# DLRM tower: five small tables looked up by one-hot matmul, a triple-row pair layout, and re-allotted PSUM tensors

A Trainium2 kernel in raw Bass, reviewed for correctness before it was run.

## The reference

~~~python
import numpy as np
import jax
import jax.numpy as jnp
def _softmax(x, axis=-1):
    return jax.nn.softmax(x, axis=axis)
def _gelu(x):
    return jax.nn.gelu(x, approximate=True)
def _silu(x):
    return jax.nn.silu(x)
def _sigmoid(x):
    return jax.nn.sigmoid(x)
def _layernorm(x, axis=-1, eps=1e-05):
    m = jnp.mean(x, axis=axis, keepdims=True)
    v = jnp.var(x, axis=axis, keepdims=True)
    return (x - m) / jnp.sqrt(v + eps)
def _scatter_add(tgt, idx, src, axis=0):
    return tgt.at[idx].add(src)
def _segment_sum(src, seg, n):
    return jax.ops.segment_sum(src, seg, n)
kernel_name = 'mk_dlrm_tower_d1_rec_r8_c88e78'
def setup_inputs(seed: int=0):
    np.random.seed(seed)
    _w = jnp.asarray
    def _rec_inputs():
        import jax
        import jax.numpy as jnp
        _tk = jax.random.key(seed)
        ids = jnp.stack([jax.random.randint(jax.random.fold_in(_tk, 200 + f), (2048,), 0, v, jnp.int32) for f, v in enumerate([1250, 1000, 125000, 1250, 1250, 1250, 12500, 1000, 12500, 12500, 1250, 1000, 12500, 1250, 1250, 1250, 1000, 1250, 1000, 1000, 12500, 1000, 1250, 1000, 1250, 1000])], axis=1)
        tbl_0 = 0.05 * jax.random.normal(jax.random.fold_in(_tk, 500 + 0), (1250, 128), jnp.float32)
        tbl_1 = 0.05 * jax.random.normal(jax.random.fold_in(_tk, 500 + 1), (1000, 128), jnp.float32)
        tbl_2 = 0.05 * jax.random.normal(jax.random.fold_in(_tk, 500 + 2), (125000, 128), jnp.float32)
        tbl_3 = 0.05 * jax.random.normal(jax.random.fold_in(_tk, 500 + 3), (1250, 128), jnp.float32)
        tbl_4 = 0.05 * jax.random.normal(jax.random.fold_in(_tk, 500 + 4), (1250, 128), jnp.float32)
        tbl_5 = 0.05 * jax.random.normal(jax.random.fold_in(_tk, 500 + 5), (1250, 128), jnp.float32)
        tbl_6 = 0.05 * jax.random.normal(jax.random.fold_in(_tk, 500 + 6), (12500, 128), jnp.float32)
        tbl_7 = 0.05 * jax.random.normal(jax.random.fold_in(_tk, 500 + 7), (1000, 128), jnp.float32)
        tbl_8 = 0.05 * jax.random.normal(jax.random.fold_in(_tk, 500 + 8), (12500, 128), jnp.float32)
        tbl_9 = 0.05 * jax.random.normal(jax.random.fold_in(_tk, 500 + 9), (12500, 128), jnp.float32)
        tbl_10 = 0.05 * jax.random.normal(jax.random.fold_in(_tk, 500 + 10), (1250, 128), jnp.float32)
        tbl_11 = 0.05 * jax.random.normal(jax.random.fold_in(_tk, 500 + 11), (1000, 128), jnp.float32)
        tbl_12 = 0.05 * jax.random.normal(jax.random.fold_in(_tk, 500 + 12), (12500, 128), jnp.float32)
        tbl_13 = 0.05 * jax.random.normal(jax.random.fold_in(_tk, 500 + 13), (1250, 128), jnp.float32)
        tbl_14 = 0.05 * jax.random.normal(jax.random.fold_in(_tk, 500 + 14), (1250, 128), jnp.float32)
        tbl_15 = 0.05 * jax.random.normal(jax.random.fold_in(_tk, 500 + 15), (1250, 128), jnp.float32)
        tbl_16 = 0.05 * jax.random.normal(jax.random.fold_in(_tk, 500 + 16), (1000, 128), jnp.float32)
        tbl_17 = 0.05 * jax.random.normal(jax.random.fold_in(_tk, 500 + 17), (1250, 128), jnp.float32)
        tbl_18 = 0.05 * jax.random.normal(jax.random.fold_in(_tk, 500 + 18), (1000, 128), jnp.float32)
        tbl_19 = 0.05 * jax.random.normal(jax.random.fold_in(_tk, 500 + 19), (1000, 128), jnp.float32)
        tbl_20 = 0.05 * jax.random.normal(jax.random.fold_in(_tk, 500 + 20), (12500, 128), jnp.float32)
        tbl_21 = 0.05 * jax.random.normal(jax.random.fold_in(_tk, 500 + 21), (1000, 128), jnp.float32)
        tbl_22 = 0.05 * jax.random.normal(jax.random.fold_in(_tk, 500 + 22), (1250, 128), jnp.float32)
        tbl_23 = 0.05 * jax.random.normal(jax.random.fold_in(_tk, 500 + 23), (1000, 128), jnp.float32)
        tbl_24 = 0.05 * jax.random.normal(jax.random.fold_in(_tk, 500 + 24), (1250, 128), jnp.float32)
        tbl_25 = 0.05 * jax.random.normal(jax.random.fold_in(_tk, 500 + 25), (1000, 128), jnp.float32)
        _rk = jax.random.fold_in(_tk, 7)
        r_bottom_output = -0.000520686 + 1.00062 * jax.random.normal(jax.random.fold_in(_rk, 101), (2048, 128), jnp.float32)
        W_top1 = 0.0456912 * jax.random.normal(jax.random.fold_in(_tk, 801), (479, 512), jnp.float32)
        W_top2 = 0.0441942 * jax.random.normal(jax.random.fold_in(_tk, 802), (512, 256), jnp.float32)
        W_top3 = 0.0625 * jax.random.normal(jax.random.fold_in(_tk, 803), (256, 1), jnp.float32)
        b_top1 = jnp.zeros((512,), jnp.float32)
        b_top2 = jnp.zeros((256,), jnp.float32)
        return (r_bottom_output, ids, tbl_0, tbl_1, tbl_2, tbl_3, tbl_4, tbl_5, tbl_6, tbl_7, tbl_8, tbl_9, tbl_10, tbl_11, tbl_12, tbl_13, tbl_14, tbl_15, tbl_16, tbl_17, tbl_18, tbl_19, tbl_20, tbl_21, tbl_22, tbl_23, tbl_24, tbl_25, W_top1, b_top1, W_top2, b_top2, W_top3)
    r_bottom_output, ids, tbl_0, tbl_1, tbl_2, tbl_3, tbl_4, tbl_5, tbl_6, tbl_7, tbl_8, tbl_9, tbl_10, tbl_11, tbl_12, tbl_13, tbl_14, tbl_15, tbl_16, tbl_17, tbl_18, tbl_19, tbl_20, tbl_21, tbl_22, tbl_23, tbl_24, tbl_25, W_top1, b_top1, W_top2, b_top2, W_top3 = _rec_inputs()
    def _L0_rec_setup():
        import jax, jax.numpy as jnp
        import numpy as np
        NUM_FEATURES = 27
        _TRIU_I, _TRIU_J = np.triu_indices(NUM_FEATURES, k=1)
        key = jax.random.key(seed)
        k1, k2 = jax.random.split(key)
        bottom_output = jax.random.normal(k1, (2048, 128), dtype=jnp.float32)
        embeddings = jax.random.normal(k2, (2048, 26, 128), dtype=jnp.float32)
        return {'bottom_output': bottom_output, 'embeddings': embeddings}
    _L0_rec_all = _L0_rec_setup()
    _L0_rec_in = {k: v for k, v in _L0_rec_all.items() if k in ()}
    del _L0_rec_all
    return {'r_bottom_output': r_bottom_output, 'ids': ids, 'tbl_0': tbl_0, 'tbl_1': tbl_1, 'tbl_2': tbl_2, 'tbl_3': tbl_3, 'tbl_4': tbl_4, 'tbl_5': tbl_5, 'tbl_6': tbl_6, 'tbl_7': tbl_7, 'tbl_8': tbl_8, 'tbl_9': tbl_9, 'tbl_10': tbl_10, 'tbl_11': tbl_11, 'tbl_12': tbl_12, 'tbl_13': tbl_13, 'tbl_14': tbl_14, 'tbl_15': tbl_15, 'tbl_16': tbl_16, 'tbl_17': tbl_17, 'tbl_18': tbl_18, 'tbl_19': tbl_19, 'tbl_20': tbl_20, 'tbl_21': tbl_21, 'tbl_22': tbl_22, 'tbl_23': tbl_23, 'tbl_24': tbl_24, 'tbl_25': tbl_25, 'W_top1': W_top1, 'b_top1': b_top1, 'W_top2': W_top2, 'b_top2': b_top2, 'W_top3': W_top3}
def reference(r_bottom_output, ids, tbl_0, tbl_1, tbl_2, tbl_3, tbl_4, tbl_5, tbl_6, tbl_7, tbl_8, tbl_9, tbl_10, tbl_11, tbl_12, tbl_13, tbl_14, tbl_15, tbl_16, tbl_17, tbl_18, tbl_19, tbl_20, tbl_21, tbl_22, tbl_23, tbl_24, tbl_25, W_top1, b_top1, W_top2, b_top2, W_top3):
    import jax
    import jax.numpy as jnp
    def _L0_rec_ref(bottom_output, embeddings):
        import jax, jax.numpy as jnp
        import numpy as np
        NUM_FEATURES = 27
        _TRIU_I, _TRIU_J = np.triu_indices(NUM_FEATURES, k=1)
        all_emb = jnp.concatenate([bottom_output[:, None, :], embeddings], axis=1)
        gram = jnp.einsum('bfd,bgd->bfg', all_emb, all_emb)
        return gram[:, _TRIU_I, _TRIU_J]
    e = jnp.stack([tbl_0[ids[:, 0]], tbl_1[ids[:, 1]], tbl_2[ids[:, 2]], tbl_3[ids[:, 3]], tbl_4[ids[:, 4]], tbl_5[ids[:, 5]], tbl_6[ids[:, 6]], tbl_7[ids[:, 7]], tbl_8[ids[:, 8]], tbl_9[ids[:, 9]], tbl_10[ids[:, 10]], tbl_11[ids[:, 11]], tbl_12[ids[:, 12]], tbl_13[ids[:, 13]], tbl_14[ids[:, 14]], tbl_15[ids[:, 15]], tbl_16[ids[:, 16]], tbl_17[ids[:, 17]], tbl_18[ids[:, 18]], tbl_19[ids[:, 19]], tbl_20[ids[:, 20]], tbl_21[ids[:, 21]], tbl_22[ids[:, 22]], tbl_23[ids[:, 23]], tbl_24[ids[:, 24]], tbl_25[ids[:, 25]]], axis=1)
    z = _L0_rec_ref(r_bottom_output, e)
    z = z.reshape(z.shape[0], -1)
    h = jnp.concatenate([z, r_bottom_output], axis=1)
    h = jnp.maximum(h @ W_top1 + b_top1, 0.0)
    h = jnp.maximum(h @ W_top2 + b_top2, 0.0)
    y = h @ W_top3
    return y
_drawn_inputs = setup_inputs
def setup_inputs(seed=0):
    import zlib
    import numpy as np
    out = dict(_drawn_inputs(seed))
    spreads = {'b_top1': (0.0, 0.1), 'b_top2': (0.0, 0.1)}
    factors = {}
    for name, (base, spread) in spreads.items():
        noise = np.random.default_rng([zlib.crc32(name.encode()), seed]).standard_normal(out[name].shape)
        drawn = base * np.exp(spread * noise) if base else spread * noise
        out[name] = jnp.asarray(drawn.astype(out[name].dtype))
    for name, factor in factors.items():
        out[name] = (out[name] * factor).astype(out[name].dtype)
    return out
~~~

## The kernel before

This version passed the check below.

~~~python
from contextlib import ExitStack
import numpy as np
import concourse.bass as bass
from concourse import mybir
ACT = mybir.ActivationFunctionType
ALU = mybir.AluOpType
F32 = mybir.dt.float32
I32 = mybir.dt.int32
P = 128
NUM_TABLES = 26
F = NUM_TABLES + 1
GROUP = 4
GROUPS = [list(range(a, min(a + GROUP, F))) for a in range(1, F, GROUP)]
NG = len(GROUPS)
QUAD = 32
NQUAD = P // QUAD
HALVES = 2
PER_QUAD = P // HALVES // NQUAD
PAIR = 2 * P
def pair_rows():
    pieces, row = [], 0
    for f in range(F - 1):
        g = f + 1
        while g < F:
            n = min(F - g, P - row % P)
            pieces.append((f, g, row // P, row % P, n))
            g += n
            row += n
    return pieces, row
PIECES, NPAIRS = pair_rows()
ZCHUNKS = -(-NPAIRS // P)
def tower(nc, bottomT, ids, tables, W1, b1, W2, b2, W3, out):
    B = bottomT.shape[1]
    TILES = B // P
    NPAIR_TILES = B // PAIR
    H1, H2 = W1.shape[1], W2.shape[1]
    M1, M2 = H1 // P, H2 // P
    chunk_rows = [min(P, NPAIRS - P * c) for c in range(ZCHUNKS)] + [P]
    chunk_first = [P * c for c in range(ZCHUNKS)] + [NPAIRS]
    PACKED = 16 * len(PIECES)
    with ExitStack() as ctx:
        def sb(name, shape, dt=F32):
            return ctx.enter_context(nc.sbuf_tensor(name, shape, dt))
        def sem(name):
            return ctx.enter_context(nc.semaphore(name))
        identity = sb("identity", [P, P])
        ids_all = sb("ids_all", [P, TILES + 1, NUM_TABLES], I32)
        ids_now = [sb(f"ids_now{p}", [P, NUM_TABLES], I32) for p in range(2)]
        rows = [sb(f"rows{p}", [P, F, P]) for p in range(2)]
        embT = [sb(f"embT{p}", [P, P, F]) for p in range(2)]
        bottom = sb("bottom", [P, B])
        gram = sb("gram", [F, F, PAIR])
        z = sb("z", [P, ZCHUNKS, PAIR])
        w1 = sb("w1", [P, ZCHUNKS + 1, H1])
        w2 = sb("w2", [P, M1, H2])
        w3 = sb("w3", [P, M2])
        bias1 = sb("bias1", [P, M1])
        bias2 = sb("bias2", [P, M2])
        h1 = sb("h1", [P, M1, PAIR])
        h2 = sb("h2", [P, M2, PAIR])
        y = sb("y", [1, PAIR])
        turned = [ctx.enter_context(nc.psum_tensor(f"turned{b}", [P, GROUP, P], F32)) for b in range(2)]
        gram_ps = [ctx.enter_context(nc.psum_tensor(f"gram_ps{h}", [P, PER_QUAD, F], F32)) for h in range(HALVES)]
        h1_ps = [ctx.enter_context(nc.psum_tensor(f"h1_ps{b}", [P, 512], F32)) for b in range(2)]
        h2_ps = [ctx.enter_context(nc.psum_tensor(f"h2_ps{b}", [P, 512], F32)) for b in range(2)]
        y_ps = h1_ps[0][0:1, 0:PAIR]
        ids_loaded = sem("ids_loaded")
        bottom_loaded = sem("bottom_loaded")
        weights_loaded = sem("weights_loaded")
        identity_zero = sem("identity_zero")
        identity_ready = sem("identity_ready")
        pad_ready = sem("pad_ready")
        ids_staged = sem("ids_staged")
        tile_begun = sem("tile_begun")
        gathered = [[sem(f"gathered{p}_{g}") for g in range(NG)] for p in range(2)]
        group_turned = sem("group_turned")
        group_placed = sem("group_placed")
        bottom_placed = sem("bottom_placed")
        gram_done = sem("gram_done")
        gram_moved = sem("gram_moved")
        z_packed = sem("z_packed")
        h1_done = sem("h1_done")
        h1_ready = sem("h1_ready")
        h2_done = sem("h2_done")
        h2_ready = sem("h2_ready")
        y_done = sem("y_done")
        y_ready = sem("y_ready")
        y_stored = sem("y_stored")
        WEIGHT_LOADS = len(chunk_rows) + 4
        block = ctx.enter_context(nc.Block())
        @block.sync
        def _(sp):
            sp.dma_start(ids_all[:, 0:TILES, :], ids.rearrange("(t p) f -> p t f", p=P)).then_inc(ids_loaded, 16)
            sp.dma_start(bottom[:], bottomT).then_inc(bottom_loaded, 16)
            def pack(i, first):
                if not first:
                    sp.wait_ge(h1_done, M1 * i)
                    sp.wait_ge(ids_loaded, 16)
                sp.wait_ge(gram_moved, 2 * HALVES * (i + 1))
                for f, g, chunk, row, n in PIECES:
                    sp.dma_start(z[row:row + n, chunk, :], gram[g:g + n, f, :]).then_inc(z_packed, 16)
            pack(0, True)
            with sp.Fori(1, NPAIR_TILES) as i:
                pack(i, False)
        @block.gpsimd
        def _(pool):
            pool.memset(identity[:], 0.0).then_inc(identity_zero, 1)
            pool.wait_ge(identity_zero, 1)
            pool.affine_select(out=identity[:], in_=identity[:], compare_op=ALU.not_equal, fill=1.0, base=0,
                               pattern=[[-1, P]], channel_multiplier=1).then_inc(identity_ready, 1)
            def gather(i, p, first):
                if not first:
                    pool.wait_ge(group_turned, NG * (2 * i + p - 1))
                pool.wait_ge(ids_staged, 2 * i + p + 1)
                pool.sem_inc(tile_begun, 1)
                for g, features in enumerate(GROUPS):
                    for f in features:
                        pool.indirect_dma_start(
                            rows[p][:, f, :], None, tables[f - 1],
                            bass.IndirectOffsetOnAxis(ap=ids_now[p][:, f - 1:f], axis=0),
                        ).then_inc(gathered[p][g], 16)
            for p in range(2):
                gather(0, p, True)
            with pool.Fori(1, NPAIR_TILES) as i:
                for p in range(2):
                    gather(i, p, False)
        @block.tensor
        def _(pe):
            def turn(i, p, first):
                for g, features in enumerate(GROUPS):
                    b = (NG * p + g) % 2
                    pe.wait_ge(gathered[p][g], 16 * len(features) * (i + 1))
                    if not (first and NG * p + g < 2):
                        pe.wait_ge(group_placed, NG * (2 * i + p) + g - 1)
                    for k, f in enumerate(features):
                        mm = pe.transpose(turned[b][:, k, :], rows[p][:, f, :], identity[:])
                    mm.then_inc(group_turned, 1)
            def grams(i, p, first):
                pe.wait_ge(group_placed, NG * (2 * i + p + 1))
                pe.wait_ge(bottom_placed, 2 * i + p + 1)
                for h in range(HALVES):
                    if not (first and p == 0):
                        pe.wait_ge(gram_moved, HALVES * (2 * i + p - 1) + h + 1)
                    for q in range(PER_QUAD):
                        for c in range(NQUAD):
                            e = embT[p][:, (h * NQUAD + c) * PER_QUAD + q, :]
                            mm = pe.matmul(gram_ps[h][QUAD * c:QUAD * c + F, q, :], e, e, start=True, stop=True)
                    mm.then_inc(gram_done, 1)
            def mlp(j, first):
                pe.wait_ge(z_packed, PACKED * (j + 1))
                for m in range(M1):
                    if m == 0 and not first:
                        pe.wait_ge(y_ready, j)
                    if m >= 2:
                        pe.wait_ge(h1_ready, M1 * j + m - 1)
                    for k, n in enumerate(chunk_rows):
                        x = z[0:n, k, :] if k < ZCHUNKS else bottom[:, bass.ds(PAIR * j, PAIR)]
                        mm = pe.matmul(h1_ps[m % 2][:, 0:PAIR], w1[0:n, k, P * m:P * m + P], x,
                                       start=(k == 0), stop=(k == ZCHUNKS))
                    mm.then_inc(h1_done, 1)
                for m in range(M2):
                    for k in range(M1):
                        if m == 0:
                            pe.wait_ge(h1_ready, M1 * j + k + 1)
                        mm = pe.matmul(h2_ps[m % 2][:, 0:PAIR], w2[:, k, P * m:P * m + P], h1[:, k, :],
                                       start=(k == 0), stop=(k == M1 - 1))
                    mm.then_inc(h2_done, 1)
                for k in range(M2):
                    pe.wait_ge(h2_ready, M2 * j + k + 1)
                    mm = pe.matmul(y_ps, w3[:, k:k + 1], h2[:, k, :], start=(k == 0), stop=(k == M2 - 1))
                mm.then_inc(y_done, 1)
            pe.wait_ge(identity_ready, 1)
            for p in range(2):
                turn(0, p, True)
                grams(0, p, True)
            pe.wait_ge(weights_loaded, 16 * WEIGHT_LOADS)
            pe.wait_ge(bottom_loaded, 16)
            turn(1, 0, False)
            grams(1, 0, False)
            mlp(0, True)
            turn(1, 1, False)
            grams(1, 1, False)
            with pe.Fori(2, NPAIR_TILES) as i:
                turn(i, 0, False)
                grams(i, 0, False)
                mlp(i - 1, False)
                turn(i, 1, False)
                grams(i, 1, False)
            mlp(NPAIR_TILES - 1, False)
        @block.vector
        def _(dve):
            def stage_ids(t, slot):
                dve.tensor_copy(ids_now[slot][:], ids_all[:, bass.ds(t, 1), :].rearrange("p a f -> p (a f)")).then_inc(ids_staged, 1)
            def place(i, p, first):
                if not first:
                    dve.wait_ge(gram_done, HALVES * (2 * i + p - 1))
                dve.tensor_copy(embT[p][:, :, 0], bottom[:, bass.ds(P * (2 * i + p), P)]).then_inc(bottom_placed, 1)
                for g, features in enumerate(GROUPS):
                    n = len(features)
                    dve.wait_ge(group_turned, NG * (2 * i + p) + g + 1)
                    dve.tensor_copy(embT[p][:, :, features[0]:features[0] + n],
                                    turned[(NG * p + g) % 2][:, 0:n, :].rearrange("p f s -> p s f"),
                                    ).then_inc(group_placed, 1)
            dve.memset(ids_all[:, TILES, :], 0).then_inc(pad_ready, 1)
            dve.wait_ge(ids_loaded, 16)
            stage_ids(0, 0)
            dve.wait_ge(bottom_loaded, 16)
            dve.wait_ge(pad_ready, 1)
            stage_ids(1, 1)
            place(0, 0, True)
            stage_ids(2, 0)
            place(0, 1, True)
            with dve.Fori(1, NPAIR_TILES) as i:
                stage_ids(2 * i + 1, 1)
                place(i, 0, False)
                stage_ids(2 * i + 2, 0)
                place(i, 1, False)
        @block.scalar
        def _(act):
            for k, n in enumerate(chunk_rows):
                act.dma_start(w1[0:n, k, :], W1[chunk_first[k]:chunk_first[k] + n, :]).then_inc(weights_loaded, 16)
            act.dma_start(w2[:], W2.rearrange("(k p) n -> p k n", p=P)).then_inc(weights_loaded, 16)
            for tile, dram in ((w3, W3), (bias1, b1), (bias2, b2)):
                act.dma_start(tile[:], dram).then_inc(weights_loaded, 16)
            def move_gram(i, p, first):
                if p == 0 and not first:
                    act.wait_ge(z_packed, PACKED * i)
                for h in range(HALVES):
                    act.wait_ge(gram_done, HALVES * (2 * i + p) + h + 1)
                    for c in range(NQUAD):
                        s = P * p + (h * NQUAD + c) * PER_QUAD
                        ins = act.copy(gram[:, :, s:s + PER_QUAD],
                                       gram_ps[h][QUAD * c:QUAD * c + F, :, :].rearrange("f s g -> f g s"))
                    ins.then_inc(gram_moved, 1)
            def mlp(j, first):
                for m in range(M1):
                    act.wait_ge(h1_done, M1 * j + m + 1)
                    if m == 0 and not first:
                        act.wait_ge(h2_done, M2 * j)
                    act.activation(h1[:, m, :], h1_ps[m % 2][:, 0:PAIR], ACT.Relu, bias=bias1[:, m:m + 1]).then_inc(h1_ready, 1)
                for m in range(M2):
                    act.wait_ge(h2_done, M2 * j + m + 1)
                    if m == 0 and not first:
                        act.wait_ge(y_done, j)
                    act.activation(h2[:, m, :], h2_ps[m % 2][:, 0:PAIR], ACT.Relu, bias=bias2[:, m:m + 1]).then_inc(h2_ready, 1)
                act.wait_ge(y_done, j + 1)
                if not first:
                    act.wait_ge(y_stored, 16 * j)
                act.copy(y[:], y_ps).then_inc(y_ready, 1)
                act.wait_ge(y_ready, j + 1)
                act.dma_start(out[:, bass.ds(PAIR * j, PAIR)], y[:]).then_inc(y_stored, 16)
            for p in range(2):
                move_gram(0, p, True)
            act.wait_ge(weights_loaded, 16 * WEIGHT_LOADS)
            move_gram(1, 0, False)
            mlp(0, True)
            move_gram(1, 1, False)
            with act.Fori(2, NPAIR_TILES) as i:
                move_gram(i, 0, False)
                mlp(i - 1, False)
                move_gram(i, 1, False)
            mlp(NPAIR_TILES - 1, False)
            act.wait_ge(y_stored, 16 * NPAIR_TILES)
def kernel(**inputs):
    import concourse.bacc as bacc
    from concourse.bass_utils import run_bass_kernel_spmd
    nc = bacc.Bacc("TRN2", target_bir_lowering=False, num_devices=1)
    arrays = {}
    def dram(name, a):
        arrays[name] = np.ascontiguousarray(a)
        return nc.dram_tensor(name, arrays[name].shape, mybir.dt.from_np(arrays[name].dtype), kind="ExternalInput").ap()
    bottomT = dram("bottomT", np.asarray(inputs["r_bottom_output"]).T)
    ids = dram("ids", inputs["ids"])
    tables = [dram(f"tbl_{n}", inputs[f"tbl_{n}"]) for n in range(NUM_TABLES)]
    W1 = dram("W1", inputs["W_top1"])
    b1 = dram("b1", np.asarray(inputs["b_top1"]).reshape(-1, P).T)
    W2 = dram("W2", inputs["W_top2"])
    b2 = dram("b2", np.asarray(inputs["b_top2"]).reshape(-1, P).T)
    W3 = dram("W3", np.asarray(inputs["W_top3"]).reshape(-1, P).T)
    B = arrays["ids"].shape[0]
    out = nc.dram_tensor("out", (1, B), F32, kind="ExternalOutput").ap()
    tower(nc, bottomT, ids, tables, W1, b1, W2, b2, W3, out)
    r = run_bass_kernel_spmd(nc, [arrays], core_ids=[0])
    return np.asarray(r.results[0]["out"]).reshape(B, 1)
~~~

## The change

The gathers of five of the 26 features, all from 1000-row tables, are replaced by on-chip lookups. Each table is split into three bf16 parts, and a one-hot matrix built from the ids selects rows through the tensor engine. The pair features are packed three at a time, so nine DMAs per pair of tiles replace the many small ones, with zero rows in `w1` covering the unused slots. To make room in PSUM for the lookups, both MLP layers and the output now share two `mlp_ps` tensors.

~~~diff
--- before.py
+++ after.py
@@ -4,41 +4,54 @@
 from concourse import mybir
 ACT = mybir.ActivationFunctionType
 ALU = mybir.AluOpType
 F32 = mybir.dt.float32
+BF16 = mybir.dt.bfloat16
 I32 = mybir.dt.int32
 P = 128
 NUM_TABLES = 26
 F = NUM_TABLES + 1
+LOOKED_UP = (17, 20, 22, 24, 26)
+GATHERED = [f for f in range(1, F) if f not in LOOKED_UP]
 GROUP = 4
-GROUPS = [list(range(a, min(a + GROUP, F))) for a in range(1, F, GROUP)]
+PARTS = 3
+def evenly_spaced(features, most):
+    runs = []
+    for f in features:
+        run = runs[-1] if runs else []
+        if run and len(run) < most and (len(run) == 1 or f - run[-1] == run[-1] - run[-2]):
+            run.append(f)
+        else:
+            runs.append([f])
+    return runs
+GROUPS = evenly_spaced(GATHERED, GROUP)
 NG = len(GROUPS)
+NL = len(LOOKED_UP)
 QUAD = 32
 NQUAD = P // QUAD
 HALVES = 2
 PER_QUAD = P // HALVES // NQUAD
 PAIR = 2 * P
-def pair_rows():
-    pieces, row = [], 0
-    for f in range(F - 1):
-        g = f + 1
-        while g < F:
-            n = min(F - g, P - row % P)
-            pieces.append((f, g, row // P, row % P, n))
-            g += n
-            row += n
-    return pieces, row
-PIECES, NPAIRS = pair_rows()
-ZCHUNKS = -(-NPAIRS // P)
-def tower(nc, bottomT, ids, tables, W1, b1, W2, b2, W3, out):
+CHUNKS = 3
+TRIPLES = []
+ZROWS = 0
+for t in range(0, F - 1, CHUNKS):
+    TRIPLES.append((t, t + 1, ZROWS, F - 1 - t))
+    ZROWS += F - 1 - t
+assert ZROWS <= P
+def tower(nc, bottomT, ids, ids_rows, tables, W1, b1, W2, b2, W3, out):
     B = bottomT.shape[1]
     TILES = B // P
     NPAIR_TILES = B // PAIR
     H1, H2 = W1.shape[1], W2.shape[1]
     M1, M2 = H1 // P, H2 // P
-    chunk_rows = [min(P, NPAIRS - P * c) for c in range(ZCHUNKS)] + [P]
-    chunk_first = [P * c for c in range(ZCHUNKS)] + [NPAIRS]
-    PACKED = 16 * len(PIECES)
+    chunk_rows = [ZROWS] * CHUNKS + [P]
+    NPAIRS = F * (F - 1) // 2
+    V = tables[LOOKED_UP[0] - 1].shape[0]
+    VCHUNKS = -(-V // P)
+    VROWS = V // VCHUNKS
+    assert VROWS * VCHUNKS == V and all(tables[f - 1].shape[0] == V for f in LOOKED_UP)
+    PACKED = 16 * len(TRIPLES)
     with ExitStack() as ctx:
         def sb(name, shape, dt=F32):
             return ctx.enter_context(nc.sbuf_tensor(name, shape, dt))
         def sem(name):
@@ -46,13 +59,19 @@
         identity = sb("identity", [P, P])
         ids_all = sb("ids_all", [P, TILES + 1, NUM_TABLES], I32)
         ids_now = [sb(f"ids_now{p}", [P, NUM_TABLES], I32) for p in range(2)]
         rows = [sb(f"rows{p}", [P, F, P]) for p in range(2)]
-        embT = [sb(f"embT{p}", [P, P, F]) for p in range(2)]
+        embT = sb("embT", [P, PAIR, F])
+        row_number_i = sb("row_number_i", [P, VCHUNKS], I32)
+        row_number = sb("row_number", [P, VCHUNKS])
+        ids_wide = sb("ids_wide", [P, NL, B], I32)
+        onehot = [sb(f"onehot{b}", [P, VCHUNKS, PAIR], BF16) for b in range(2)]
+        small = [sb(f"small{b}", [P, VCHUNKS, P]) for b in range(2)]
+        parts = sb("parts", [P, NL, PARTS, VCHUNKS, P], BF16)
         bottom = sb("bottom", [P, B])
         gram = sb("gram", [F, F, PAIR])
-        z = sb("z", [P, ZCHUNKS, PAIR])
-        w1 = sb("w1", [P, ZCHUNKS + 1, H1])
+        z = sb("z", [P, CHUNKS, PAIR])
+        w1 = sb("w1", [P, CHUNKS + 1, H1])
         w2 = sb("w2", [P, M1, H2])
         w3 = sb("w3", [P, M2])
         bias1 = sb("bias1", [P, M1])
         bias2 = sb("bias2", [P, M2])
@@ -60,11 +79,11 @@
         h2 = sb("h2", [P, M2, PAIR])
         y = sb("y", [1, PAIR])
         turned = [ctx.enter_context(nc.psum_tensor(f"turned{b}", [P, GROUP, P], F32)) for b in range(2)]
         gram_ps = [ctx.enter_context(nc.psum_tensor(f"gram_ps{h}", [P, PER_QUAD, F], F32)) for h in range(HALVES)]
-        h1_ps = [ctx.enter_context(nc.psum_tensor(f"h1_ps{b}", [P, 512], F32)) for b in range(2)]
-        h2_ps = [ctx.enter_context(nc.psum_tensor(f"h2_ps{b}", [P, 512], F32)) for b in range(2)]
-        y_ps = h1_ps[0][0:1, 0:PAIR]
+        looked_ps = [ctx.enter_context(nc.psum_tensor(f"looked_ps{b}", [P, 512], F32)) for b in range(2)]
+        mlp_ps = [ctx.enter_context(nc.psum_tensor(f"mlp_ps{b}", [P, 512], F32)) for b in range(2)]
+        y_ps = mlp_ps[0][0:1, 0:PAIR]
         ids_loaded = sem("ids_loaded")
         bottom_loaded = sem("bottom_loaded")
         weights_loaded = sem("weights_loaded")
         identity_zero = sem("identity_zero")
@@ -75,8 +94,17 @@
         gathered = [[sem(f"gathered{p}_{g}") for g in range(NG)] for p in range(2)]
         group_turned = sem("group_turned")
         group_placed = sem("group_placed")
         bottom_placed = sem("bottom_placed")
+        wide_loaded = sem("wide_loaded")
+        numbers_made = sem("numbers_made")
+        numbers_ready = sem("numbers_ready")
+        small_loaded = [sem(f"small_loaded{b}") for b in range(2)]
+        part_done = sem("part_done")
+        onehot_built = sem("onehot_built")
+        looked_up = sem("looked_up")
+        lookup_placed = sem("lookup_placed")
+        w1_zero = sem("w1_zero")
         gram_done = sem("gram_done")
         gram_moved = sem("gram_moved")
         z_packed = sem("z_packed")
         h1_done = sem("h1_done")
@@ -85,21 +113,36 @@
         h2_ready = sem("h2_ready")
         y_done = sem("y_done")
         y_ready = sem("y_ready")
         y_stored = sem("y_stored")
-        WEIGHT_LOADS = len(chunk_rows) + 4
+        WEIGHT_LOADS = F - 1 + 1 + 4
+        PART_STEPS = 2 * PARTS - 1
+        def uses_before(i, n):
+            if n >= 2:
+                return NL * i + n - 1
+            return NL * i - (NL - n) % 2
         block = ctx.enter_context(nc.Block())
         @block.sync
         def _(sp):
             sp.dma_start(ids_all[:, 0:TILES, :], ids.rearrange("(t p) f -> p t f", p=P)).then_inc(ids_loaded, 16)
             sp.dma_start(bottom[:], bottomT).then_inc(bottom_loaded, 16)
+            for n, f in enumerate(LOOKED_UP):
+                sp.dma_start(ids_wide[:, n, :], ids_rows[n:n + 1, :].to_broadcast([P, B])).then_inc(wide_loaded, 16)
+            sp.wait_ge(w1_zero, 1)
+            w1_row = 0
+            for f in range(F - 1):
+                first_f, first_g, row, n = TRIPLES[f // CHUNKS]
+                row += f + 1 - first_g
+                n = F - 1 - f
+                sp.dma_start(w1[row:row + n, f - first_f, :], W1[w1_row:w1_row + n, :]).then_inc(weights_loaded, 16)
+                w1_row += n
+            sp.dma_start(w1[:, CHUNKS, :], W1[NPAIRS:NPAIRS + P, :]).then_inc(weights_loaded, 16)
             def pack(i, first):
                 if not first:
                     sp.wait_ge(h1_done, M1 * i)
-                    sp.wait_ge(ids_loaded, 16)
                 sp.wait_ge(gram_moved, 2 * HALVES * (i + 1))
-                for f, g, chunk, row, n in PIECES:
-                    sp.dma_start(z[row:row + n, chunk, :], gram[g:g + n, f, :]).then_inc(z_packed, 16)
+                for f, g, row, n in TRIPLES:
+                    sp.dma_start(z[row:row + n, :, :], gram[g:g + n, f:f + CHUNKS, :]).then_inc(z_packed, 16)
             pack(0, True)
             with sp.Fori(1, NPAIR_TILES) as i:
                 pack(i, False)
         @block.gpsimd
@@ -107,8 +150,9 @@
             pool.memset(identity[:], 0.0).then_inc(identity_zero, 1)
             pool.wait_ge(identity_zero, 1)
             pool.affine_select(out=identity[:], in_=identity[:], compare_op=ALU.not_equal, fill=1.0, base=0,
                                pattern=[[-1, P]], channel_multiplier=1).then_inc(identity_ready, 1)
+            pool.iota(row_number_i[:], pattern=[[VROWS, VCHUNKS]], base=0, channel_multiplier=1).then_inc(numbers_made, 1)
             def gather(i, p, first):
                 if not first:
                     pool.wait_ge(group_turned, NG * (2 * i + p - 1))
                 pool.wait_ge(ids_staged, 2 * i + p + 1)
@@ -125,8 +169,19 @@
                 for p in range(2):
                     gather(i, p, False)
         @block.tensor
         def _(pe):
+            def look_up(i, first):
+                for n in range(NL):
+                    pe.wait_ge(onehot_built, NL * i + n + 1)
+                    if not (first and n < 2):
+                        pe.wait_ge(lookup_placed, uses_before(i, n))
+                    for c in range(VCHUNKS):
+                        for part in range(PARTS):
+                            mm = pe.matmul(looked_ps[n % 2][:, 0:PAIR], parts[0:VROWS, n, part, c, :],
+                                           onehot[n % 2][0:VROWS, c, :], start=(c == 0 and part == 0),
+                                           stop=(c == VCHUNKS - 1 and part == PARTS - 1))
+                    mm.then_inc(looked_up, 1)
             def turn(i, p, first):
                 for g, features in enumerate(GROUPS):
                     b = (NG * p + g) % 2
                     pe.wait_ge(gathered[p][g], 16 * len(features) * (i + 1))
@@ -136,15 +191,16 @@
                         mm = pe.transpose(turned[b][:, k, :], rows[p][:, f, :], identity[:])
                     mm.then_inc(group_turned, 1)
             def grams(i, p, first):
                 pe.wait_ge(group_placed, NG * (2 * i + p + 1))
-                pe.wait_ge(bottom_placed, 2 * i + p + 1)
+                pe.wait_ge(bottom_placed, i + 1)
+                pe.wait_ge(lookup_placed, NL * (i + 1))
                 for h in range(HALVES):
                     if not (first and p == 0):
                         pe.wait_ge(gram_moved, HALVES * (2 * i + p - 1) + h + 1)
                     for q in range(PER_QUAD):
                         for c in range(NQUAD):
-                            e = embT[p][:, (h * NQUAD + c) * PER_QUAD + q, :]
+                            e = embT[:, P * p + (h * NQUAD + c) * PER_QUAD + q, :]
                             mm = pe.matmul(gram_ps[h][QUAD * c:QUAD * c + F, q, :], e, e, start=True, stop=True)
                     mm.then_inc(gram_done, 1)
             def mlp(j, first):
                 pe.wait_ge(z_packed, PACKED * (j + 1))
@@ -153,35 +209,39 @@
                         pe.wait_ge(y_ready, j)
                     if m >= 2:
                         pe.wait_ge(h1_ready, M1 * j + m - 1)
                     for k, n in enumerate(chunk_rows):
-                        x = z[0:n, k, :] if k < ZCHUNKS else bottom[:, bass.ds(PAIR * j, PAIR)]
-                        mm = pe.matmul(h1_ps[m % 2][:, 0:PAIR], w1[0:n, k, P * m:P * m + P], x,
-                                       start=(k == 0), stop=(k == ZCHUNKS))
+                        x = z[0:n, k, :] if k < CHUNKS else bottom[:, bass.ds(PAIR * j, PAIR)]
+                        mm = pe.matmul(mlp_ps[m % 2][:, 0:PAIR], w1[0:n, k, P * m:P * m + P], x,
+                                       start=(k == 0), stop=(k == CHUNKS))
                     mm.then_inc(h1_done, 1)
                 for m in range(M2):
                     for k in range(M1):
                         if m == 0:
                             pe.wait_ge(h1_ready, M1 * j + k + 1)
-                        mm = pe.matmul(h2_ps[m % 2][:, 0:PAIR], w2[:, k, P * m:P * m + P], h1[:, k, :],
+                        mm = pe.matmul(mlp_ps[m % 2][:, 0:PAIR], w2[:, k, P * m:P * m + P], h1[:, k, :],
                                        start=(k == 0), stop=(k == M1 - 1))
                     mm.then_inc(h2_done, 1)
                 for k in range(M2):
                     pe.wait_ge(h2_ready, M2 * j + k + 1)
                     mm = pe.matmul(y_ps, w3[:, k:k + 1], h2[:, k, :], start=(k == 0), stop=(k == M2 - 1))
                 mm.then_inc(y_done, 1)
             pe.wait_ge(identity_ready, 1)
+            pe.wait_ge(part_done, PART_STEPS * NL)
+            look_up(0, True)
             for p in range(2):
                 turn(0, p, True)
                 grams(0, p, True)
             pe.wait_ge(weights_loaded, 16 * WEIGHT_LOADS)
             pe.wait_ge(bottom_loaded, 16)
+            look_up(1, False)
             turn(1, 0, False)
             grams(1, 0, False)
             mlp(0, True)
             turn(1, 1, False)
             grams(1, 1, False)
             with pe.Fori(2, NPAIR_TILES) as i:
+                look_up(i, False)
                 turn(i, 0, False)
                 grams(i, 0, False)
                 mlp(i - 1, False)
                 turn(i, 1, False)
@@ -190,36 +250,69 @@
         @block.vector
         def _(dve):
             def stage_ids(t, slot):
                 dve.tensor_copy(ids_now[slot][:], ids_all[:, bass.ds(t, 1), :].rearrange("p a f -> p (a f)")).then_inc(ids_staged, 1)
+            def build_onehots(i, first):
+                for n in range(NL):
+                    if not (first and n < 2):
+                        dve.wait_ge(looked_up, uses_before(i, n))
+                    for c in range(VCHUNKS):
+                        ins = dve.tensor_scalar(onehot[n % 2][:, c, :], ids_wide[:, n, bass.ds(PAIR * i, PAIR)],
+                                                row_number[:, c:c + 1], None, ALU.is_equal)
+                    ins.then_inc(onehot_built, 1)
+            def place_bottom(i, first):
+                if not first:
+                    dve.wait_ge(gram_done, 2 * HALVES * i)
+                dve.tensor_copy(embT[:, :, 0], bottom[:, bass.ds(PAIR * i, PAIR)]).then_inc(bottom_placed, 1)
             def place(i, p, first):
                 if not first:
                     dve.wait_ge(gram_done, HALVES * (2 * i + p - 1))
-                dve.tensor_copy(embT[p][:, :, 0], bottom[:, bass.ds(P * (2 * i + p), P)]).then_inc(bottom_placed, 1)
                 for g, features in enumerate(GROUPS):
                     n = len(features)
+                    step = features[1] - features[0] if n > 1 else 1
                     dve.wait_ge(group_turned, NG * (2 * i + p) + g + 1)
-                    dve.tensor_copy(embT[p][:, :, features[0]:features[0] + n],
+                    dve.tensor_copy(embT[:, P * p:P * p + P, features[0]:features[-1] + 1:step],
                                     turned[(NG * p + g) % 2][:, 0:n, :].rearrange("p f s -> p s f"),
                                     ).then_inc(group_placed, 1)
             dve.memset(ids_all[:, TILES, :], 0).then_inc(pad_ready, 1)
             dve.wait_ge(ids_loaded, 16)
             stage_ids(0, 0)
-            dve.wait_ge(bottom_loaded, 16)
+            dve.memset(w1[:], 0.0).then_inc(w1_zero, 1)
             dve.wait_ge(pad_ready, 1)
             stage_ids(1, 1)
+            dve.wait_ge(numbers_made, 1)
+            dve.tensor_copy(row_number[:], row_number_i[:]).then_inc(numbers_ready, 1)
+            for n in range(NL):
+                x = small[n % 2][0:VROWS]
+                dve.wait_ge(small_loaded[n % 2], 16 * (n // 2 + 1))
+                for part in range(PARTS):
+                    dve.tensor_copy(parts[0:VROWS, n, part], x).then_inc(part_done, 1)
+                    if part < PARTS - 1:
+                        dve.wait_ge(part_done, PART_STEPS * n + 2 * part + 1)
+                        dve.tensor_tensor(x, x, parts[0:VROWS, n, part], ALU.subtract).then_inc(part_done, 1)
+                        dve.wait_ge(part_done, PART_STEPS * n + 2 * part + 2)
+            dve.wait_ge(numbers_ready, 1)
+            dve.wait_ge(wide_loaded, 16 * NL)
+            build_onehots(0, True)
+            dve.wait_ge(bottom_loaded, 16)
+            place_bottom(0, True)
             place(0, 0, True)
             stage_ids(2, 0)
             place(0, 1, True)
             with dve.Fori(1, NPAIR_TILES) as i:
                 stage_ids(2 * i + 1, 1)
+                build_onehots(i, False)
+                place_bottom(i, False)
                 place(i, 0, False)
                 stage_ids(2 * i + 2, 0)
                 place(i, 1, False)
         @block.scalar
         def _(act):
-            for k, n in enumerate(chunk_rows):
-                act.dma_start(w1[0:n, k, :], W1[chunk_first[k]:chunk_first[k] + n, :]).then_inc(weights_loaded, 16)
+            for n, f in enumerate(LOOKED_UP):
+                if n >= 2:
+                    act.wait_ge(part_done, PART_STEPS * (n - 1))
+                act.dma_start(small[n % 2][0:VROWS], tables[f - 1].rearrange("(c p) d -> p c d", p=VROWS)
+                              ).then_inc(small_loaded[n % 2], 16)
             act.dma_start(w2[:], W2.rearrange("(k p) n -> p k n", p=P)).then_inc(weights_loaded, 16)
             for tile, dram in ((w3, W3), (bias1, b1), (bias2, b2)):
                 act.dma_start(tile[:], dram).then_inc(weights_loaded, 16)
             def move_gram(i, p, first):
@@ -231,32 +324,41 @@
                         s = P * p + (h * NQUAD + c) * PER_QUAD
                         ins = act.copy(gram[:, :, s:s + PER_QUAD],
                                        gram_ps[h][QUAD * c:QUAD * c + F, :, :].rearrange("f s g -> f g s"))
                     ins.then_inc(gram_moved, 1)
+            def place_lookups(i, first):
+                if not first:
+                    act.wait_ge(gram_done, 2 * HALVES * i)
+                for n, f in enumerate(LOOKED_UP):
+                    act.wait_ge(looked_up, NL * i + n + 1)
+                    act.copy(embT[:, :, f], looked_ps[n % 2][:, 0:PAIR]).then_inc(lookup_placed, 1)
             def mlp(j, first):
                 for m in range(M1):
                     act.wait_ge(h1_done, M1 * j + m + 1)
                     if m == 0 and not first:
                         act.wait_ge(h2_done, M2 * j)
-                    act.activation(h1[:, m, :], h1_ps[m % 2][:, 0:PAIR], ACT.Relu, bias=bias1[:, m:m + 1]).then_inc(h1_ready, 1)
+                    act.activation(h1[:, m, :], mlp_ps[m % 2][:, 0:PAIR], ACT.Relu, bias=bias1[:, m:m + 1]).then_inc(h1_ready, 1)
                 for m in range(M2):
                     act.wait_ge(h2_done, M2 * j + m + 1)
                     if m == 0 and not first:
                         act.wait_ge(y_done, j)
-                    act.activation(h2[:, m, :], h2_ps[m % 2][:, 0:PAIR], ACT.Relu, bias=bias2[:, m:m + 1]).then_inc(h2_ready, 1)
+                    act.activation(h2[:, m, :], mlp_ps[m % 2][:, 0:PAIR], ACT.Relu, bias=bias2[:, m:m + 1]).then_inc(h2_ready, 1)
                 act.wait_ge(y_done, j + 1)
                 if not first:
                     act.wait_ge(y_stored, 16 * j)
                 act.copy(y[:], y_ps).then_inc(y_ready, 1)
                 act.wait_ge(y_ready, j + 1)
                 act.dma_start(out[:, bass.ds(PAIR * j, PAIR)], y[:]).then_inc(y_stored, 16)
+            place_lookups(0, True)
             for p in range(2):
                 move_gram(0, p, True)
             act.wait_ge(weights_loaded, 16 * WEIGHT_LOADS)
+            place_lookups(1, False)
             move_gram(1, 0, False)
             mlp(0, True)
             move_gram(1, 1, False)
             with act.Fori(2, NPAIR_TILES) as i:
+                place_lookups(i, False)
                 move_gram(i, 0, False)
                 mlp(i - 1, False)
                 move_gram(i, 1, False)
             mlp(NPAIR_TILES - 1, False)
@@ -270,15 +372,16 @@
         arrays[name] = np.ascontiguousarray(a)
         return nc.dram_tensor(name, arrays[name].shape, mybir.dt.from_np(arrays[name].dtype), kind="ExternalInput").ap()
     bottomT = dram("bottomT", np.asarray(inputs["r_bottom_output"]).T)
     ids = dram("ids", inputs["ids"])
+    ids_rows = dram("ids_rows", np.asarray(inputs["ids"]).T[[f - 1 for f in LOOKED_UP]])
     tables = [dram(f"tbl_{n}", inputs[f"tbl_{n}"]) for n in range(NUM_TABLES)]
     W1 = dram("W1", inputs["W_top1"])
     b1 = dram("b1", np.asarray(inputs["b_top1"]).reshape(-1, P).T)
     W2 = dram("W2", inputs["W_top2"])
     b2 = dram("b2", np.asarray(inputs["b_top2"]).reshape(-1, P).T)
     W3 = dram("W3", np.asarray(inputs["W_top3"]).reshape(-1, P).T)
     B = arrays["ids"].shape[0]
     out = nc.dram_tensor("out", (1, B), F32, kind="ExternalOutput").ap()
-    tower(nc, bottomT, ids, tables, W1, b1, W2, b2, W3, out)
+    tower(nc, bottomT, ids, ids_rows, tables, W1, b1, W2, b2, W3, out)
     r = run_bass_kernel_spmd(nc, [arrays], core_ids=[0])
     return np.asarray(r.results[0]["out"]).reshape(B, 1)
~~~

## The check

The check is the build for the chip, then a run in the instruction-level simulator with its race detector on. The run must end, and the outputs must be finite and agree with the reference within bounds. The ways it can end:

A. it passes
B. a data race: two accesses to the same memory (SBUF, PSUM or DRAM) that nothing orders, a PSUM bank conflict among them
C. a semaphore race: a wait that different increments can meet, or an increment or clear that is not ordered with a wait and can change what the wait sees
D. deadlock or hang: instructions wait on each other for ever, whether the build finds the cycle, the simulator stops, or the run times out
E. NaN or inf turns up in an output or on the way
F. wrong values: finite, but they differ from the reference by more than the check allows
G. a read of memory that was never written or still holds another tile's data, or an access out of bounds
H. the build refuses the kernel: no space, an operand or instruction that the hardware rules do not allow, or a check of the builder such as low-precision accumulation
I. the chip stops the program with an error

## The review, before the run

**PSUM of the MLP (least trusted).** Before, layer 1 used `h1_ps` and layer 2 used `h2_ps`. Now both use `mlp_ps[m % 2]`, while the waits in PE's `mlp` are unchanged. Take trip j, with M1 = 4 and M2 = 2:
- Layer 1, m=0 waits `y_ready >= j`, which covers the last `y_ps` read. m=1 is covered by the earlier `h2_ready` wait.
- Layer 1, m=2 and m=3 wait `h1_ready >= 4j+1` and `4j+2`. Both are right.
- Layer 2, m=0 writes `mlp_ps[0]`. Its last tenant is layer 1, m=2, which ACT reads in `act.activation(h1[:, m, :], mlp_ps[m % 2]...)`. That read is finished only at `h1_ready = 4j+3`.
- The wait before the first layer-2 matmul is `pe.wait_ge(h1_ready, M1 * j + k + 1)` with k=0, so 4j+1. PE already passed 4j+2 for m=3. The k=0 matmul (`start=True`) and the k=1 matmul (wait 4j+2) are therefore not ordered after ACT's read of m=2. Only k=2 waits for 4j+3.
- No other wait of PE closes this. PE's write and ACT's read share bytes, bank and partitions.
- Layer 2, m=1 follows the wait for 4j+4, and `y_ps` follows `h2_ready >= 2j+1`. Both are safe.

In time, the four fp32 matmuls of m=3 probably outlast ACT's read, so the values may well come out right. The order is still not enforced, and a happens-before detector should report it in `mlp(0)`.

**Lookup buffers.** `uses_before(i, n)` gives 5i-1 for n=0 and 5i for n=1. Buffer 0 was last used by n=4, so n=0 needs 5i; the two values are swapped. Other waits cover this:
- `grams(i-1, ·)` on PE already waited `lookup_placed >= 5i`.
- DVE's `place(i-1, 1)` waited on a `group_turned` that PE raises after `look_up(i-1)`.
- For n >= 2 the value 5i+n-1 is exact.

**embT.** It is now one tensor for the pair. `place_bottom` and `place_lookups` wait `gram_done >= 4i`. `place` waits 2(2i+p-1), the last reader of its half. `grams` waits for all three producers. ACT and DVE write different feature columns.

**Table parts.** There are five `part_done` steps per table, with waits at 5n+1 to 5n+4. ACT reloads `small` after 5(n-1), which is the end of the table that used the same slot. PE waits for 25. Safe.

**Groups.** There are six: four of 4 features, [18,19] and [21,23,25]. The parity `(NG * p + g) % 2` alternates, and the wait for u-1 is right for two `turned` buffers. `gathered` counts follow `len(features)`.

**Pair layout.** Nine triples give ZROWS = 126. Feature f goes to row offset f-t of its triple, in `triu` order. The remaining rows of `w1` stay zero through the memset, ordered by `w1_zero`. `z` rows 0..125 are all written and finite. `PACKED` is 144.

**Weight loads.** SP issues 27 and ACT issues 4, which equals 31.

**Lookup index and numerics.** 1000 = 8 × 125. The iota 125c+p matches `"(c p) d -> p c d"`. Ids are exact in fp32. Three bf16 parts recover about 24 bits, and accumulation is in fp32.

**Space.** SBUF sums to about 200 KiB per partition, against about 208 usable according to the Trainium skill's SBUF page. PSUM still uses eight banks.

**Deadlock.** Startup runs ids, `w1_zero`, parts, one-hots, lookup, placement, gram, without a cycle. In the loops ACT and PE keep the same order.

**Build.** The stepped slice `features[0]:features[-1] + 1:step` and `to_broadcast` are new forms, and both are plausible.

A 6%, B 86%, C 2%, D 1%, E 1%, F 1%, G 1%, H 2%, I 0%.

Forecast: B

## The result

The version failed with a data race.

~~~text
PsumBankConflict: PSUM bank conflict (core 0): Activation READ(mlp_ps0) and the earlier PE WRITE(mlp_ps0) both use PSUM bank 6, partitions 0-31, and nothing orders them: the earlier instruction is PE instruction #705 and engine Activation is only synchronized with PE instructions through #699. Two engines may not access one 2048-byte PSUM bank within the same 32-partition quadrant at the same time, reads included and whether or not their bytes overlap (here partitions 0-127 on PE and 0-127 on Activation): the bank is one single-ported RAM per partition and the hardware does not arbitrate. On trn2 the NEFF runs to completion and NRT reports TRAINIUM_NC_ERROR_TYPE_PSUM_COLLISION (NRT_EXEC_COMPLETED_WITH_ERR, code 1004), a colliding read can return corrupted data and a colliding Activation or DVE write is mostly dropped; measured for every pairing of a PE write, an Activation read or write and a DVE read or write in one block, clean across quadrants and across banks. Order the two with a semaphore wait, or put them on different banks. (neuron-cc's scheduler fences such pairs, in a pass concourse does not run; Tile serializes the accesses to each PSUM bank.)
Prior Instruction I-1190 :  PE Matmult wait:S[h1_ready]>=2 out=[dt.float32@mlp_ps0_set:[[512, 128], [1, 256]]] in=[dt.float32@h1_set+256:[[1024, 128], [1, 256]], dt.float32@w2_set+256:[[1024, 128], [1, 128]]] start_tensor_calc=False stop_tensor_calc=False tile_size=(128, 128) tile_position=(0, 0) 
Current Instruction I-2388 : ACT Activation wait:S[h1_done]>=3 out=[dt.float32@h1_set+512:[[1024, 128], [1, 256]]] in=[dt.float32@mlp_ps0_set:[[512, 128], [1, 256]], dt.float32@bias1_set+2:[[4, 128], [1, 1]], 1, 0] func=ActivationFunctionType.Relu  update:S[h1_ready]++1
~~~

## The repair

A later version passed the same check. Against the failing version:

~~~diff
--- before.py
+++ after.py
@@ -217,7 +217,7 @@
                 for m in range(M2):
                     for k in range(M1):
                         if m == 0:
-                            pe.wait_ge(h1_ready, M1 * j + k + 1)
+                            pe.wait_ge(h1_ready, M1 * j + max(k + 1, M1 - 1))
                         mm = pe.matmul(mlp_ps[m % 2][:, 0:PAIR], w2[:, k, P * m:P * m + P], h1[:, k, :],
                                        start=(k == 0), stop=(k == M1 - 1))
                     mm.then_inc(h2_done, 1)
~~~

## Why

The change puts both MLP layers into one pair of PSUM tensors. Layer 1 writes `mlp_ps[m % 2]` for m = 0 to 3, and layer 2 writes `mlp_ps[m % 2]` for m = 0 and 1. Layer 2 used to have `h2_ps`, whose reads in the trip before were already covered by PE's `h2_ready` waits, so its own wait had to prove only that its input `h1[:, k, :]` was ready. The wait kept that meaning: `pe.wait_ge(h1_ready, M1 * j + k + 1)`. Its output tensor now has an earlier tenant in the same trip, and for m=0 nothing before the k=2 matmul waits for that tenant to be read.

The tool's two instructions can be placed exactly:
- The PE matmul reads `h1_set+256` and `w2_set+256`, waits `h1_ready` >= 2, and has neither start nor stop set. That is layer 2, m=0, k=1. Since `M1 * j + k + 1` is 2, j is 0, so it belongs to `mlp(0, True)`.
- The Activation waits `h1_done` >= 3, writes `h1_set+512` and uses `bias1_set+2`. That is layer 1, m=2 of the same j.

Both touch `mlp_ps0`. ACT raises `h1_ready` to 3 only when its m=2 read is complete. PE's strongest earlier wait is the one before layer 1, m=3: `M1 * j + m - 1` = 2. The k=0 wait asks for 1 and the k=1 wait for 2, so both pass while the m=2 read may be pending. Only k=2 asks for 3.

In the other direction, ACT has waited for `h1_done` >= 3, which is raised by the last matmul of m=2. The instruction numbers agree. If #699 is that matmul, the four of m=3 are #700 to #703, k=0 is #704 and k=1 is #705. The k=0 matmul is as unordered as k=1; the message names only k=1. Later trips use the same formulas with another j.

The repair changes that one wait to `M1 * j + max(k + 1, M1 - 1)`. For k = 0 to 3 it asks for 4j+3, 4j+3, 4j+3 and 4j+4. The first write of layer 2 into `mlp_ps[0]` now follows ACT's read of m=2. Layer 2, m=1 already followed 4j+4, so `mlp_ps[1]` was safe, and `y_ps` follows `h2_ready`. This is a cure: it adds the missing order between the read and the overwrite.

Nothing else changed, and the repaired version passed. The lookups, the one-hots, the triples, the shared `embT` and the new slice forms therefore needed no change for the check to pass. The two swapped results of `uses_before` for n=0 and n=1 remain in the passing version. Other waits cover them.

The evidence does not settle whether the failing version's values would have been wrong. The report lists the PE write as the earlier instruction, but gives no times. What the later wait costs in speed is not shown.

## On a chip

Yes, it can do harm: the Trainium skill's PSUM page states that a TensorE write overlapping a ScalarE read of one bank and quadrant raises the collision error with status 1004, and that colliding reads mostly get wrong data. Without an overlap in time, a late ACT read would still, by the code, take layer-2 partial sums in place of layer 1, m=2. No chip run of this kernel is shown.

## The review in hindsight

The review named the fault, its place and its letter. The deciding step was to ask which layer-1 tile last held `mlp_ps[0]` and when its reader finishes: "That read is finished only at `h1_ready = 4j+3`". It then compared this with PE's strongest earlier wait, 4j+2. Its k=1 matmul and its "in `mlp(0)`" match the tool's message, which does not name k=0.

One remark was weakly based: "the four fp32 matmuls of m=3 probably outlast ACT's read". No figure was given for it. The wait for m=3 and ACT's start on m=2 both follow the end of ACT's m=1 activation, so the two can start close together. The report lists the PE write first, though it gives no times. The forecast did not depend on the remark.

Its judgement that the swapped `uses_before` values are covered by other waits was borne out, since they are unchanged in the version that passed.

## What to carry to other kernels

When two stages are moved onto one PSUM tensor, list the tenants of each bank in order, and for each overwrite find the wait that proves the previous tenant has been read. A wait written for an input being ready need not do this, even when it counts the same semaphore: compare its number with the count raised by the last reader. The Trainium skill's PSUM page gives the unit to check, which is bank and 32-partition quadrant, with reads included.
